# Small-table one-hot lookup moved to three bf16 parts: table splitting across the Scalar and Vector engines, the bf16 one-hot ring, and the semaphores that tie them to the PE

A Trainium2 kernel in raw Bass, reviewed for correctness before it was run.

## The reference

~~~python
import numpy as np
import jax
import jax.numpy as jnp
def _softmax(x, axis=-1):
    return jax.nn.softmax(x, axis=axis)
def _gelu(x):
    return jax.nn.gelu(x, approximate=True)
def _silu(x):
    return jax.nn.silu(x)
def _sigmoid(x):
    return jax.nn.sigmoid(x)
def _layernorm(x, axis=-1, eps=1e-05):
    m = jnp.mean(x, axis=axis, keepdims=True)
    v = jnp.var(x, axis=axis, keepdims=True)
    return (x - m) / jnp.sqrt(v + eps)
def _scatter_add(tgt, idx, src, axis=0):
    return tgt.at[idx].add(src)
def _segment_sum(src, seg, n):
    return jax.ops.segment_sum(src, seg, n)
kernel_name = 'mk_dlrm_tower_d1_rec_r8_503080'
def setup_inputs(seed: int=0):
    np.random.seed(seed)
    _w = jnp.asarray
    def _rec_inputs():
        import jax
        import jax.numpy as jnp
        _tk = jax.random.key(seed)
        dense_ctx = jax.random.normal(jax.random.fold_in(_tk, 190), (512, 16), jnp.float32)
        ids = jnp.stack([jax.random.randint(jax.random.fold_in(_tk, 200 + f), (512,), 0, v, jnp.int32) for f, v in enumerate([1000, 12500, 12500, 1000, 12500, 12500, 125000, 12500, 12500, 12500, 1000, 12500, 1250, 1000, 1250, 1250, 12500, 12500, 125000, 1000, 12500, 1250, 1000, 1000, 1250, 12500, 12500, 12500, 1000, 1000, 1250, 1000, 1250, 1000, 1000, 1000, 12500, 1250, 12500, 1000])], axis=1)
        tbl_0 = 0.05 * jax.random.normal(jax.random.fold_in(_tk, 500 + 0), (1000, 64), jnp.float32)
        tbl_1 = 0.05 * jax.random.normal(jax.random.fold_in(_tk, 500 + 1), (12500, 64), jnp.float32)
        tbl_2 = 0.05 * jax.random.normal(jax.random.fold_in(_tk, 500 + 2), (12500, 64), jnp.float32)
        tbl_3 = 0.05 * jax.random.normal(jax.random.fold_in(_tk, 500 + 3), (1000, 64), jnp.float32)
        tbl_4 = 0.05 * jax.random.normal(jax.random.fold_in(_tk, 500 + 4), (12500, 64), jnp.float32)
        tbl_5 = 0.05 * jax.random.normal(jax.random.fold_in(_tk, 500 + 5), (12500, 64), jnp.float32)
        tbl_6 = 0.05 * jax.random.normal(jax.random.fold_in(_tk, 500 + 6), (125000, 64), jnp.float32)
        tbl_7 = 0.05 * jax.random.normal(jax.random.fold_in(_tk, 500 + 7), (12500, 64), jnp.float32)
        tbl_8 = 0.05 * jax.random.normal(jax.random.fold_in(_tk, 500 + 8), (12500, 64), jnp.float32)
        tbl_9 = 0.05 * jax.random.normal(jax.random.fold_in(_tk, 500 + 9), (12500, 64), jnp.float32)
        tbl_10 = 0.05 * jax.random.normal(jax.random.fold_in(_tk, 500 + 10), (1000, 64), jnp.float32)
        tbl_11 = 0.05 * jax.random.normal(jax.random.fold_in(_tk, 500 + 11), (12500, 64), jnp.float32)
        tbl_12 = 0.05 * jax.random.normal(jax.random.fold_in(_tk, 500 + 12), (1250, 64), jnp.float32)
        tbl_13 = 0.05 * jax.random.normal(jax.random.fold_in(_tk, 500 + 13), (1000, 64), jnp.float32)
        tbl_14 = 0.05 * jax.random.normal(jax.random.fold_in(_tk, 500 + 14), (1250, 64), jnp.float32)
        tbl_15 = 0.05 * jax.random.normal(jax.random.fold_in(_tk, 500 + 15), (1250, 64), jnp.float32)
        tbl_16 = 0.05 * jax.random.normal(jax.random.fold_in(_tk, 500 + 16), (12500, 64), jnp.float32)
        tbl_17 = 0.05 * jax.random.normal(jax.random.fold_in(_tk, 500 + 17), (12500, 64), jnp.float32)
        tbl_18 = 0.05 * jax.random.normal(jax.random.fold_in(_tk, 500 + 18), (125000, 64), jnp.float32)
        tbl_19 = 0.05 * jax.random.normal(jax.random.fold_in(_tk, 500 + 19), (1000, 64), jnp.float32)
        tbl_20 = 0.05 * jax.random.normal(jax.random.fold_in(_tk, 500 + 20), (12500, 64), jnp.float32)
        tbl_21 = 0.05 * jax.random.normal(jax.random.fold_in(_tk, 500 + 21), (1250, 64), jnp.float32)
        tbl_22 = 0.05 * jax.random.normal(jax.random.fold_in(_tk, 500 + 22), (1000, 64), jnp.float32)
        tbl_23 = 0.05 * jax.random.normal(jax.random.fold_in(_tk, 500 + 23), (1000, 64), jnp.float32)
        tbl_24 = 0.05 * jax.random.normal(jax.random.fold_in(_tk, 500 + 24), (1250, 64), jnp.float32)
        tbl_25 = 0.05 * jax.random.normal(jax.random.fold_in(_tk, 500 + 25), (12500, 64), jnp.float32)
        tbl_26 = 0.05 * jax.random.normal(jax.random.fold_in(_tk, 500 + 26), (12500, 64), jnp.float32)
        tbl_27 = 0.05 * jax.random.normal(jax.random.fold_in(_tk, 500 + 27), (12500, 64), jnp.float32)
        tbl_28 = 0.05 * jax.random.normal(jax.random.fold_in(_tk, 500 + 28), (1000, 64), jnp.float32)
        tbl_29 = 0.05 * jax.random.normal(jax.random.fold_in(_tk, 500 + 29), (1000, 64), jnp.float32)
        tbl_30 = 0.05 * jax.random.normal(jax.random.fold_in(_tk, 500 + 30), (1250, 64), jnp.float32)
        tbl_31 = 0.05 * jax.random.normal(jax.random.fold_in(_tk, 500 + 31), (1000, 64), jnp.float32)
        tbl_32 = 0.05 * jax.random.normal(jax.random.fold_in(_tk, 500 + 32), (1250, 64), jnp.float32)
        tbl_33 = 0.05 * jax.random.normal(jax.random.fold_in(_tk, 500 + 33), (1000, 64), jnp.float32)
        tbl_34 = 0.05 * jax.random.normal(jax.random.fold_in(_tk, 500 + 34), (1000, 64), jnp.float32)
        tbl_35 = 0.05 * jax.random.normal(jax.random.fold_in(_tk, 500 + 35), (1000, 64), jnp.float32)
        tbl_36 = 0.05 * jax.random.normal(jax.random.fold_in(_tk, 500 + 36), (12500, 64), jnp.float32)
        tbl_37 = 0.05 * jax.random.normal(jax.random.fold_in(_tk, 500 + 37), (1250, 64), jnp.float32)
        tbl_38 = 0.05 * jax.random.normal(jax.random.fold_in(_tk, 500 + 38), (12500, 64), jnp.float32)
        tbl_39 = 0.05 * jax.random.normal(jax.random.fold_in(_tk, 500 + 39), (1000, 64), jnp.float32)
        _rk = jax.random.fold_in(_tk, 7)
        W_top1 = 0.0354441 * jax.random.normal(jax.random.fold_in(_tk, 801), (796, 512), jnp.float32)
        W_top2 = 0.0441942 * jax.random.normal(jax.random.fold_in(_tk, 802), (512, 256), jnp.float32)
        W_top3 = 0.0625 * jax.random.normal(jax.random.fold_in(_tk, 803), (256, 1), jnp.float32)
        b_top1 = jnp.zeros((512,), jnp.float32)
        b_top2 = jnp.zeros((256,), jnp.float32)
        return (dense_ctx, ids, tbl_0, tbl_1, tbl_2, tbl_3, tbl_4, tbl_5, tbl_6, tbl_7, tbl_8, tbl_9, tbl_10, tbl_11, tbl_12, tbl_13, tbl_14, tbl_15, tbl_16, tbl_17, tbl_18, tbl_19, tbl_20, tbl_21, tbl_22, tbl_23, tbl_24, tbl_25, tbl_26, tbl_27, tbl_28, tbl_29, tbl_30, tbl_31, tbl_32, tbl_33, tbl_34, tbl_35, tbl_36, tbl_37, tbl_38, tbl_39, W_top1, b_top1, W_top2, b_top2, W_top3)
    dense_ctx, ids, tbl_0, tbl_1, tbl_2, tbl_3, tbl_4, tbl_5, tbl_6, tbl_7, tbl_8, tbl_9, tbl_10, tbl_11, tbl_12, tbl_13, tbl_14, tbl_15, tbl_16, tbl_17, tbl_18, tbl_19, tbl_20, tbl_21, tbl_22, tbl_23, tbl_24, tbl_25, tbl_26, tbl_27, tbl_28, tbl_29, tbl_30, tbl_31, tbl_32, tbl_33, tbl_34, tbl_35, tbl_36, tbl_37, tbl_38, tbl_39, W_top1, b_top1, W_top2, b_top2, W_top3 = _rec_inputs()
    def _L0_rec_setup():
        import jax, jax.numpy as jnp
        import numpy as np
        def _pair_indices(num_fields):
            i_idx, j_idx = np.triu_indices(num_fields, k=1)
            return (jnp.asarray(i_idx), jnp.asarray(j_idx))
        key = jax.random.key(seed)
        k1, k2 = jax.random.split(key)
        B, F, D = (256, 40, 64)
        P = F * (F - 1) // 2
        x = jax.random.normal(k1, (B, F, D), dtype=jnp.float32)
        W = jax.random.normal(k2, (P, D, D), dtype=jnp.float32) * (1.0 / np.sqrt(D))
        return {'x': x, 'W': W}
    _L0_rec_all = _L0_rec_setup()
    _L0_rec_in = {k: v for k, v in _L0_rec_all.items() if k in ('W',)}
    del _L0_rec_all
    return {'dense_ctx': dense_ctx, 'ids': ids, 'tbl_0': tbl_0, 'tbl_1': tbl_1, 'tbl_2': tbl_2, 'tbl_3': tbl_3, 'tbl_4': tbl_4, 'tbl_5': tbl_5, 'tbl_6': tbl_6, 'tbl_7': tbl_7, 'tbl_8': tbl_8, 'tbl_9': tbl_9, 'tbl_10': tbl_10, 'tbl_11': tbl_11, 'tbl_12': tbl_12, 'tbl_13': tbl_13, 'tbl_14': tbl_14, 'tbl_15': tbl_15, 'tbl_16': tbl_16, 'tbl_17': tbl_17, 'tbl_18': tbl_18, 'tbl_19': tbl_19, 'tbl_20': tbl_20, 'tbl_21': tbl_21, 'tbl_22': tbl_22, 'tbl_23': tbl_23, 'tbl_24': tbl_24, 'tbl_25': tbl_25, 'tbl_26': tbl_26, 'tbl_27': tbl_27, 'tbl_28': tbl_28, 'tbl_29': tbl_29, 'tbl_30': tbl_30, 'tbl_31': tbl_31, 'tbl_32': tbl_32, 'tbl_33': tbl_33, 'tbl_34': tbl_34, 'tbl_35': tbl_35, 'tbl_36': tbl_36, 'tbl_37': tbl_37, 'tbl_38': tbl_38, 'tbl_39': tbl_39, 'W_top1': W_top1, 'b_top1': b_top1, 'W_top2': W_top2, 'b_top2': b_top2, 'W_top3': W_top3, 'L0_rec_W': _L0_rec_in['W']}
def reference(dense_ctx, ids, tbl_0, tbl_1, tbl_2, tbl_3, tbl_4, tbl_5, tbl_6, tbl_7, tbl_8, tbl_9, tbl_10, tbl_11, tbl_12, tbl_13, tbl_14, tbl_15, tbl_16, tbl_17, tbl_18, tbl_19, tbl_20, tbl_21, tbl_22, tbl_23, tbl_24, tbl_25, tbl_26, tbl_27, tbl_28, tbl_29, tbl_30, tbl_31, tbl_32, tbl_33, tbl_34, tbl_35, tbl_36, tbl_37, tbl_38, tbl_39, W_top1, b_top1, W_top2, b_top2, W_top3, L0_rec_W):
    import jax
    import jax.numpy as jnp
    def _L0_rec_ref(x, W):
        import jax, jax.numpy as jnp
        import numpy as np
        def _pair_indices(num_fields):
            i_idx, j_idx = np.triu_indices(num_fields, k=1)
            return (jnp.asarray(i_idx), jnp.asarray(j_idx))
        B, F, D = x.shape
        i_idx, j_idx = _pair_indices(F)
        vi = x[:, i_idx, :]
        vj = x[:, j_idx, :]
        viW = jnp.einsum('bpd,pde->bpe', vi, W)
        out = jnp.einsum('bpe,bpe->bp', viW, vj)
        return out
    e = jnp.stack([tbl_0[ids[:, 0]], tbl_1[ids[:, 1]], tbl_2[ids[:, 2]], tbl_3[ids[:, 3]], tbl_4[ids[:, 4]], tbl_5[ids[:, 5]], tbl_6[ids[:, 6]], tbl_7[ids[:, 7]], tbl_8[ids[:, 8]], tbl_9[ids[:, 9]], tbl_10[ids[:, 10]], tbl_11[ids[:, 11]], tbl_12[ids[:, 12]], tbl_13[ids[:, 13]], tbl_14[ids[:, 14]], tbl_15[ids[:, 15]], tbl_16[ids[:, 16]], tbl_17[ids[:, 17]], tbl_18[ids[:, 18]], tbl_19[ids[:, 19]], tbl_20[ids[:, 20]], tbl_21[ids[:, 21]], tbl_22[ids[:, 22]], tbl_23[ids[:, 23]], tbl_24[ids[:, 24]], tbl_25[ids[:, 25]], tbl_26[ids[:, 26]], tbl_27[ids[:, 27]], tbl_28[ids[:, 28]], tbl_29[ids[:, 29]], tbl_30[ids[:, 30]], tbl_31[ids[:, 31]], tbl_32[ids[:, 32]], tbl_33[ids[:, 33]], tbl_34[ids[:, 34]], tbl_35[ids[:, 35]], tbl_36[ids[:, 36]], tbl_37[ids[:, 37]], tbl_38[ids[:, 38]], tbl_39[ids[:, 39]]], axis=1)
    z = _L0_rec_ref(e, L0_rec_W)
    z = z.reshape(z.shape[0], -1)
    h = jnp.concatenate([z, dense_ctx], axis=1)
    h = jnp.maximum(h @ W_top1 + b_top1, 0.0)
    h = jnp.maximum(h @ W_top2 + b_top2, 0.0)
    y = h @ W_top3
    return y
_drawn_inputs = setup_inputs
def setup_inputs(seed=0):
    import zlib
    import numpy as np
    out = dict(_drawn_inputs(seed))
    spreads = {'b_top1': (0.0, 0.1), 'b_top2': (0.0, 0.1)}
    factors = {}
    for name, (base, spread) in spreads.items():
        noise = np.random.default_rng([zlib.crc32(name.encode()), seed]).standard_normal(out[name].shape)
        drawn = base * np.exp(spread * noise) if base else spread * noise
        out[name] = jnp.asarray(drawn.astype(out[name].dtype))
    for name, factor in factors.items():
        out[name] = (out[name] * factor).astype(out[name].dtype)
    return out
~~~

## The kernel before

This version passed the check below.

~~~python
from contextlib import ExitStack
import numpy as np
import concourse.bass as bass
from concourse import mybir
F32 = mybir.dt.float32
I32 = mybir.dt.int32
ALU = mybir.AluOpType
ACT = mybir.ActivationFunctionType
P = 128
B = 512
BT = B // P
F = 40
D = 64
NB = F // 2
DENSE = 16
H1, H2 = 512, 256
M1, M2 = H1 // P, H2 // P
NQ = NB // 2
SMALL = 1000
TC = -(-SMALL // P)
SMALL_BLOCKS = [0, 1, 3, 5]
NSM = len(SMALL_BLOCKS)
GATHERED = [k for k in range(NB) if k not in SMALL_BLOCKS]
LO, HI = 0, 1
def slots_in_order():
    slots = []
    for k in range(NB):
        slots += [("unit", k, q, h) for q in range(k // 2) for h in (LO, HI)]
        if k % 2:
            slots += [("cell", k, k // 2, 0), ("diag", k, k // 2, 0)]
    return slots
SLOTS = slots_in_order()
NS = len(SLOTS)
AT = {s: n for n, s in enumerate(SLOTS)}
FIRST_SLOT = [0] + [next(n for n, s in enumerate(SLOTS) if s[1] == k) for k in range(1, NB)]
QUAD_END = [AT["diag", 2 * m + 1, m, 0] for m in range(NQ)]
W_AT = {n: at for at, n in enumerate(n for n, s in enumerate(SLOTS) if s[0] != "diag")}
PIECE = 8
NP = -(-len(W_AT) // PIECE)
PIECE_LAST = [max(n for n, at in W_AT.items() if at // PIECE == q) for q in range(NP)]
RW = 5
FOLDED = {6: 3, 7: 4, 8: 6, 9: 9}
FOLDS_AFTER = [0] * 22 + [2, 2, 2, 2, 2, 3, 1, 3, 7, 0]
def batches_in_order():
    out = []
    for m in range(NQ):
        units = [(k, q) for k in (2 * m, 2 * m + 1) for q in range(m)]
        n = FOLDED.get(m, 0)
        for j in range(m):
            out.append(("units", m, units[2 * j:2 * j + 2], (j + 1) * n // m > j * n // m))
        out.append(("quad", m, [], False))
    return out
BATCHES = batches_in_order()
NBATCH = len(BATCHES)
FOLDS = [u for what, m, us, folded in BATCHES if folded for u in us]
PR, UR = 20, 3
GR, XR = 4, 4
OHR = 7
def outputs(b):
    what, m, units, folded = BATCHES[b]
    out = []
    for k, q in units:
        for a in range(2):
            halves = [(AT["unit", k, q, h], a) for h in ((LO,) if folded else (LO, HI))]
            out.append((halves, [(2 * k + a, 4 * q + f) for f in range(4)]))
    if what == "quad":
        for a in range(2):
            out.append(([(AT["cell", 2 * m + 1, m, 0], a)], [(4 * m + a, 4 * m + 2 + f) for f in range(2)]))
        out.append(([(AT["diag", 2 * m + 1, m, 0], 0)], [(4 * m + 2, 4 * m + 3), (4 * m, 4 * m + 1)]))
    return out
def places():
    out, bank, used = [], 0, [0] * 4
    for b in range(NBATCH):
        widths = [len(pairs) for _, pairs in outputs(b)]
        if any(u + w > 32 for u, w in zip(used, widths)):
            bank, used = bank + 1, [0] * 4
        out.append((bank, used[:len(widths)]))
        for g, w in enumerate(widths):
            used[g] += w
    return out
PLACES = places()
NZ = PLACES[-1][0] + 1
BANK_END = [max(b for b in range(NBATCH) if PLACES[b][0] == t) for t in range(NZ)]
OPENS = {(t, g): min(b for b in range(NBATCH) if PLACES[b][0] == t and len(PLACES[b][1]) > g)
         for t in range(NZ) for g in range(4)}
CLOSES = {(t, g): max(b for b in range(NBATCH) if PLACES[b][0] == t and len(PLACES[b][1]) > g)
          for t in range(NZ) for g in range(4)}
def batch_last(b):
    what, m, units, _ = BATCHES[b]
    return AT[("unit",) + tuple(units[-1]) + (HI,)] if units else QUAD_END[m]
SLOT_BATCH = {}
for _b in range(NBATCH):
    what, m, units, _ = BATCHES[_b]
    for _u in units:
        SLOT_BATCH[AT[("unit",) + _u + (LO,)]] = SLOT_BATCH[AT[("unit",) + _u + (HI,)]] = _b
    if what == "quad":
        SLOT_BATCH[QUAD_END[m] - 1] = SLOT_BATCH[QUAD_END[m]] = _b
def groups():
    out = []
    for b in range(NBATCH):
        if b and len(out[-1]) == 1 and PLACES[b][0] == PLACES[b - 1][0]:
            out[-1].append(b)
        else:
            out.append([b])
    return out
GROUPS = groups()
LAG = 3
FOLD_LAG = 10
def sum_slots():
    at = [max(batch_last(b) + (FOLD_LAG if BATCHES[b][3] else LAG) for b in g) for g in GROUPS]
    return [min(max(at[:n + 1]), NS) for n in range(len(GROUPS))]
SUM_SLOT = sum_slots()
def sum_slot(group):
    return SUM_SLOT[GROUPS.index(group)]
BANK_END_SLOT = [next(sum_slot(g) for g in GROUPS if b in g) for b in BANK_END]
DENSE_ROW = (NZ - 1) * P + P - DENSE
PRODS = [0]
for _s in SLOTS:
    PRODS.append(PRODS[-1] + (2 if _s[0] == "diag" else 1))
def item_slot(k):
    if k < 2:
        return 0
    return max(FIRST_SLOT[k] - (1 if k < 4 else 2), FIRST_SLOT[k - 1])
def look_up_slot(k):
    return 0 if k < 4 else item_slot(k) - 2
W1_AT = 12
WARM = 5
def program(nc, ids, ids_small, small, row_of, w_cell, w_diag, tables, w1, w2, w3, b1, b2, dense, ident, sel, sel4, out):
    with ExitStack() as ctx:
        def sb(name, shape, dt=F32):
            return ctx.enter_context(nc.sbuf_tensor(name, shape, dt))
        def psum(name, shape):
            return ctx.enter_context(nc.psum_tensor(name, shape, F32))
        def sem(name):
            return ctx.enter_context(nc.semaphore(name))
        ids_sb = sb("ids_sb", [P, BT, F], I32)
        gath = sb("gath", [P, GR, BT, 2, D])
        xt = sb("xt", [P, XR, B])
        xq = sb("xq", [P, NQ, 2, B])
        row_sb = sb("row_sb", [P, TC])
        w_ring = sb("w_ring", [P, RW, PIECE * P])
        wd_sb = sb("wd_sb", [P, NB // 2, D])
        prod = sb("prod", [P, PR, 2, B])
        ident_sb = sb("ident_sb", [P, P])
        sel_sb = sb("sel_sb", [P, 62])
        sel4_sb = sb("sel4_sb", [P, 60])
        w3_sb = sb("w3_sb", [P, M2])
        b1_sb = sb("b1_sb", [P, M1])
        b2_sb = sb("b2_sb", [P, M2])
        late = sb("late", [P, 2 * NZ * B + M1 * H2])
        one_hot = xq[:, NQ - OHR:NQ, :, :]
        z_sb = late[:, 0:NZ * B].rearrange("p (t n) -> p t n", n=B)
        w1_sb = late[:, NZ * B:2 * NZ * B].rearrange("p (t n) -> p t n", n=H1)
        w2_sb = late[:, 2 * NZ * B:].rearrange("p (t n) -> p t n", n=H2)
        small_sb = late[:, 0:2 * NSM * TC * D].rearrange("p (f c d) -> p f c d", c=TC, d=D)
        ids_bc = late[:, 2 * NSM * TC * D:2 * NSM * (TC * D + B)].bitcast(I32).rearrange("p (f n) -> p f n", n=B)
        h1_sb = prod[:, 0:2, :, :].rearrange("p a c n -> p (a c) n")
        h2_sb = prod[:, 2, :, :]
        y_sb = prod[0:1, 3, 0, :]
        zeros = prod[:, PR - 1, :, :]
        u = psum("u", [P, UR, 2, B])
        xp = psum("xp", [P, B])
        zp = psum("zp", [P, B])
        h1_ps = [u[:, (NS - 3 + m // 2) % UR, m % 2, :] for m in range(M1)]
        h2_ps, y_ps = u[:, (NS - 1) % UR, :, :], xp[0:1, :]
        warm_ready = sem("warm_ready")
        ids_in = sem("ids_in")
        row_in = sem("row_in")
        small_in = [sem(f"small_in{s}") for s in range(NSM)]
        small_first_in = sem("small_first_in")
        ids_bc_in = [sem(f"ids_bc_in{s}") for s in range(NSM)]
        ident_in = sem("ident_in")
        sel_in = sem("sel_in")
        diag_in = sem("diag_in")
        w_in = [sem(f"w_in{r}") for r in range(RW)]
        tower_in = sem("tower_in")
        gathered = [sem(f"gathered{r}") for r in range(GR)]
        hot_ready = sem("hot_ready")
        hot_used = sem("hot_used")
        item_done = sem("item_done")
        x_ready = sem("x_ready")
        xq_ready = sem("xq_ready")
        u_filled = sem("u_filled")
        prod_ready = sem("prod_ready")
        folded = sem("folded")
        summed = sem("summed")
        z_ready = sem("z_ready")
        h1_mm = sem("h1_mm")
        h1_act = sem("h1_act")
        h1_dve = sem("h1_dve")
        h2_mm = sem("h2_mm")
        h2_act = sem("h2_act")
        h2_dve = sem("h2_dve")
        y_mm = sem("y_mm")
        y_ready = sem("y_ready")
        stored = sem("stored")
        block = ctx.enter_context(nc.Block())
        @block.sync
        def _(sp):
            def load_small(s):
                sp.dma_start(ids_bc[:, 2 * s:2 * s + 2, :],
                             ids_small[:, 2 * s:2 * s + 2, :]).then_inc(ids_bc_in[s], 16)
                sp.dma_start(small_sb[:, 2 * s:2 * s + 2, :, :],
                             small[:, 2 * s:2 * s + 2, :, :]).then_inc(small_in[s], 16)
            def load_w(q):
                if q >= RW:
                    sp.wait_ge(u_filled, PIECE_LAST[q - RW] + 1)
                sp.dma_start(w_ring[:, q % RW, :], w_cell[q]).then_inc(w_in[q % RW], 16)
            sp.dma_start(ids_sb[:, :, :], ids).then_inc(ids_in, 16)
            sp.dma_start(ids_bc[:, 0:2, :], ids_small[:, 0:2, :]).then_inc(ids_bc_in[0], 16)
            sp.dma_start(small_sb[:, 0:2, 0:TC // 2, :], small[:, 0:2, 0:TC // 2, :]).then_inc(small_first_in, 16)
            sp.dma_start(small_sb[:, 0:2, TC // 2:TC, :], small[:, 0:2, TC // 2:TC, :]).then_inc(small_in[0], 16)
            sp.dma_start(ident_sb[:, :], ident).then_inc(ident_in, 16)
            load_small(1)
            load_w(0)
            sp.dma_start(sel_sb[:, :], sel).then_inc(sel_in, 16)
            sp.dma_start(sel4_sb[:, :], sel4).then_inc(sel_in, 16)
            sp.dma_start(wd_sb[:, :, :], w_diag).then_inc(diag_in, 16)
            sp.wait_ge(gathered[0], 16 * 2 * BT)
            load_small(2)
            for q in range(1, NP):
                g, half = 1 + (q - 1) // 2, (q - 1) % 2
                if g < len(GATHERED):
                    sp.wait_ge(gathered[g % GR], 16 * BT * (2 * (g // GR) + 1 + half))
                load_w(q)
                if q == 2:
                    load_small(3)
                if q == W1_AT:
                    sp.wait_ge(item_done, SMALL_BLOCKS[-1] + 1)
                    sp.dma_start(w1_sb, w1).then_inc(tower_in, 16)
                    sp.dma_start(w2_sb, w2).then_inc(tower_in, 16)
                    sp.dma_start(w3_sb[:, :], w3).then_inc(tower_in, 16)
                    sp.dma_start(b1_sb[:, :], b1).then_inc(tower_in, 16)
                    sp.dma_start(b2_sb[:, :], b2).then_inc(tower_in, 16)
                    sp.dma_start(z_sb[P - DENSE:P, NZ - 1, :], dense).then_inc(tower_in, 16)
            sp.wait_ge(y_ready, 1)
            sp.dma_start(out, y_sb).then_inc(stored, 16)
            sp.wait_ge(stored, 16)
        @block.gpsimd
        def _(pool):
            def gather(g, half):
                k = GATHERED[g]
                f = 2 * k + half
                if half == 0 and g:
                    pool.wait_ge(gathered[(g - 1) % GR], 16 * 2 * BT * ((g - 1) // GR + 1))
                if half == 0 and g >= GR:
                    pool.wait_ge(item_done, GATHERED[g - GR] + 1)
                if half and g:
                    pool.wait_ge(gathered[g % GR], 16 * BT * (2 * (g // GR) + 1))
                for t in range(BT):
                    pool.indirect_dma_start(
                        gath[:, g % GR, t, half, :], None, tables[f],
                        bass.IndirectOffsetOnAxis(ap=ids_sb[:, t, f:f + 1], axis=0),
                    ).then_inc(gathered[g % GR], 16)
            def fold(k, q):
                lo, hi = AT["unit", k, q, LO], AT["unit", k, q, HI]
                pool.wait_ge(prod_ready, PRODS[hi + 1])
                pool.tensor_tensor(prod[:, lo % PR, :, :], prod[:, lo % PR, :, :], prod[:, hi % PR, :, :],
                                   ALU.add).then_inc(folded, 1)
            pool.wait_ge(ids_in, 16)
            done = 0
            for g in range(len(GATHERED)):
                for half in range(2):
                    gather(g, half)
                    for k, q in FOLDS[done:done + FOLDS_AFTER[2 * g + half]]:
                        fold(k, q)
                    done += FOLDS_AFTER[2 * g + half]
            for k, q in FOLDS[done:]:
                fold(k, q)
        @block.scalar
        def _(act):
            act.dma_start(row_sb[:, :], row_of).then_inc(row_in, 16)
            def take_sums(t):
                act.wait_ge(summed, BANK_END[t] + 1)
                act.activation(z_sb[:, t, :], zp[:, :], ACT.Copy).then_inc(z_ready, 1)
            for k in range(NB):
                for t in range(NZ - 1):
                    if k and item_slot(k - 1) <= BANK_END_SLOT[t] < item_slot(k):
                        take_sums(t)
                act.wait_ge(item_done, k + 1)
                if k >= XR:
                    act.wait_ge(prod_ready, PRODS[QUAD_END[(k - XR) // 2] + 1])
                act.activation(xt[:, k % XR, :], xp[:, :], ACT.Copy).then_inc(x_ready, 1)
                act.wait_ge(x_ready, k + 1)
                for h in range(2):
                    for half in range(2):
                        to, of = 64 * (k % 2) + 32 * half, 64 * half + 32 * h
                        act.activation(xq[to:to + 32, k // 2, h, :], xt[of:of + 32, k % XR, :],
                                       ACT.Copy).then_inc(xq_ready, 1)
            for t in range(NZ - 1):
                if BANK_END_SLOT[t] >= item_slot(NB - 1):
                    take_sums(t)
            act.wait_ge(summed, NBATCH)
            act.activation(z_sb[0:P - DENSE, NZ - 1, :], zp[0:P - DENSE, :], ACT.Copy).then_inc(z_ready, 1)
            act.wait_ge(tower_in, 16 * 6)
            for m in range(0, M1, 2):
                act.wait_ge(h1_mm, m + 1)
                act.activation(h1_sb[:, m, :], h1_ps[m], ACT.Relu,
                               bias=b1_sb[:, m:m + 1]).then_inc(h1_act, 1)
            act.wait_ge(h2_mm, 1)
            act.activation(h2_sb[:, 0, :], h2_ps[:, 0, :], ACT.Relu,
                           bias=b2_sb[:, 0:1]).then_inc(h2_act, 1)
            act.wait_ge(y_mm, 1)
            act.activation(y_sb, y_ps, ACT.Copy).then_inc(y_ready, 1)
        @block.tensor
        def _(pe):
            def form_item(k):
                if k:
                    pe.wait_ge(x_ready, k)
                if k in GATHERED:
                    g = GATHERED.index(k)
                    pe.wait_ge(ident_in, 16)
                    pe.wait_ge(gathered[g % GR], 16 * 2 * BT * (g // GR + 1))
                    for t in range(BT):
                        rows = gath[:, g % GR, t, :, :].rearrange("p a d -> p (a d)")
                        mm = pe.transpose(xp[:, t * P:(t + 1) * P], rows, ident_sb[:, :])
                    mm.then_inc(item_done, 1)
                    return
                s = SMALL_BLOCKS.index(k)
                if s == 0:
                    pe.wait_ge(small_first_in, 16)
                else:
                    pe.wait_ge(small_in[s], 16)
                for c in range(TC):
                    if s == 0 and c == TC // 2:
                        pe.wait_ge(small_in[0], 16)
                    pe.wait_ge(hot_ready, TC * s + c + 1)
                    for half in range(2):
                        mm = pe.matmul(xp[half * D:half * D + D, :], small_sb[:, 2 * s + half, c, :],
                                       one_hot[:, (TC * s + c) % OHR, half, :], start=c == 0, stop=c == TC - 1)
                    if c < TC - 1:
                        mm.then_inc(hot_used, 1)
                mm.then_inc(item_done, 1)
            def fill(n):
                what, k, m, h = SLOTS[n]
                if n >= UR:
                    pe.wait_ge(prod_ready, PRODS[n - UR + 1])
                if what == "diag":
                    pe.wait_ge(diag_in, 16)
                    pe.wait_ge(x_ready, k + 1)
                    pe.matmul(u[D:P, n % UR, 0, :], wd_sb[0:D, m, :], xt[0:D, (k - 1) % XR, :], start=True, stop=True)
                    pe.matmul(u[0:D, n % UR, 1, :], wd_sb[D:P, m, :], xt[D:P, k % XR, :],
                              start=True, stop=True).then_inc(u_filled, 1)
                    return
                q, at = divmod(W_AT[n], PIECE)
                if at == 0:
                    pe.wait_ge(w_in[q % RW], 16 * (q // RW + 1))
                moving = k if what == "unit" else k - 1
                if n in FIRST_SLOT:
                    pe.wait_ge(x_ready, moving + 1)
                for a in range(2):
                    rows = slice(a * D, a * D + D)
                    mm = pe.matmul(u[:, n % UR, a, :], w_ring[rows, q % RW, at * P:(at + 1) * P],
                                   xt[rows, moving % XR, :], start=True, stop=True)
                mm.then_inc(u_filled, 1)
            def sum_batch(b):
                what, m, units, is_folded = BATCHES[b]
                bank, rows = PLACES[b]
                if bank > 0 and b == BANK_END[bank - 1] + 1:
                    pe.wait_ge(z_ready, bank)
                if b == 0:
                    pe.wait_ge(sel_in, 32)
                pe.wait_ge(prod_ready, PRODS[batch_last(b) + 1])
                if is_folded:
                    pe.wait_ge(folded, FOLDS.index(units[-1]) + 1)
                outs = outputs(b)
                rounds = len(outs[0][0])
                for r in range(rounds):
                    for g, (halves, pairs) in enumerate(outs):
                        n, a = halves[r]
                        s = rows[g]
                        column = sel4_sb[:, 28 - s:60 - s] if len(pairs) == 4 else sel_sb[:, 30 - s:62 - s]
                        mm = pe.matmul(zp[32 * g:32 * g + 32, :], column, prod[:, n % PR, a, :],
                                       start=r == 0 and b == OPENS[bank, g],
                                       stop=r == rounds - 1 and b == CLOSES[bank, g])
                mm.then_inc(summed, 1)
            def top_tile(t):
                pe.wait_ge(z_ready, t + 1)
                for m in range(M1):
                    if t == 0:
                        pe.wait_ge(prod_ready, PRODS[NS - 2 + m // 2])
                    mm = pe.matmul(h1_ps[m], w1_sb[:, t, m * P:(m + 1) * P], z_sb[:, t, :],
                                   start=t == 0, stop=t == NZ - 1)
                    if t == NZ - 1:
                        mm.then_inc(h1_mm, 1)
            pe.wait_ge(warm_ready, 1)
            for _ in range(WARM):
                pe.matmul(u[:, 0, 0, :], zeros[:, 0, 0:P], zeros[:, 1, :], start=True, stop=True)
            for n in range(NS):
                for k in range(NB):
                    if item_slot(k) == n:
                        form_item(k)
                fill(n)
                for group in GROUPS:
                    if sum_slot(group) == n:
                        for b in group:
                            sum_batch(b)
            pe.wait_ge(tower_in, 16 * 6)
            for t in range(NZ - 2):
                top_tile(t)
            for group in GROUPS:
                if sum_slot(group) == NS:
                    for b in group:
                        sum_batch(b)
            for t in range(NZ - 2, NZ):
                top_tile(t)
            for t in range(M1):
                if t % 2 == 0:
                    pe.wait_ge(h1_act, t // 2 + 1)
                else:
                    pe.wait_ge(h1_dve, t // 2 + 1)
                for m in range(M2):
                    mm = pe.matmul(h2_ps[:, m, :], w2_sb[:, t, m * P:(m + 1) * P], h1_sb[:, t, :],
                                   start=t == 0, stop=t == M1 - 1)
                    if t == M1 - 1:
                        mm.then_inc(h2_mm, 1)
            pe.wait_ge(h2_act, 1)
            pe.matmul(y_ps, w3_sb[:, 0:1], h2_sb[:, 0, :], start=True, stop=False)
            pe.wait_ge(h2_dve, 1)
            pe.matmul(y_ps, w3_sb[:, 1:2], h2_sb[:, 1, :], start=False, stop=True).then_inc(y_mm, 1)
        @block.vector
        def _(dve):
            def look_up(s):
                for c in range(TC):
                    h = TC * s + c
                    if h >= OHR:
                        s0, c0 = divmod(h - OHR, TC)
                        if c0 == TC - 1:
                            dve.wait_ge(item_done, SMALL_BLOCKS[s0] + 1)
                        else:
                            dve.wait_ge(hot_used, (TC - 1) * s0 + c0 + 1)
                    if c == 0:
                        dve.wait_ge(ids_bc_in[s], 16)
                    dve.tensor_scalar(one_hot[:, h % OHR, :, :], ids_bc[:, 2 * s:2 * s + 2, :], row_sb[:, c:c + 1],
                                      None, ALU.is_equal).then_inc(hot_ready, 1)
            def multiply(n):
                what, k, m, h = SLOTS[n]
                dve.wait_ge(u_filled, n + 1)
                if n >= PR:
                    dve.wait_ge(summed, SLOT_BATCH[n - PR] + 1)
                if what == "diag":
                    dve.tensor_tensor(prod[D:P, n % PR, 0, :], u[D:P, n % UR, 0, :], xt[D:P, (k - 1) % XR, :],
                                      ALU.mult).then_inc(prod_ready, 1)
                    dve.tensor_tensor(prod[0:D, n % PR, 0, :], u[0:D, n % UR, 1, :], xt[0:D, k % XR, :],
                                      ALU.mult).then_inc(prod_ready, 1)
                    return
                if what == "unit":
                    if k == 2 * m + 2:
                        dve.wait_ge(xq_ready, 8 * (m + 1))
                    x = xq[:, m, h, :]
                else:
                    dve.wait_ge(x_ready, k + 1)
                    x = xt[:, k % XR, :]
                x = x.unsqueeze(1).broadcast_to([P, 2, B])
                dve.tensor_tensor(prod[:, n % PR, :, :], u[:, n % UR, :, :], x, ALU.mult).then_inc(prod_ready, 1)
            dve.memset(zeros, 0.0).then_inc(warm_ready, 1)
            dve.wait_ge(row_in, 16)
            for n in range(NS):
                for s, k in enumerate(SMALL_BLOCKS):
                    if look_up_slot(k) == n:
                        look_up(s)
                multiply(n)
            dve.wait_ge(tower_in, 16 * 6)
            for m in range(1, M1, 2):
                dve.wait_ge(h1_mm, m + 1)
                dve.tensor_scalar(h1_sb[:, m, :], h1_ps[m], b1_sb[:, m:m + 1], 0.0,
                                  ALU.add, ALU.max).then_inc(h1_dve, 1)
            dve.wait_ge(h2_mm, 2)
            dve.tensor_scalar(h2_sb[:, 1, :], h2_ps[:, 1, :], b2_sb[:, 1:2], 0.0,
                              ALU.add, ALU.max).then_inc(h2_dve, 1)
def pair_number(order, i, j):
    a, b = sorted((order[i], order[j]))
    return a * F - a * (a + 1) // 2 + b - a - 1, order[i] > order[j]
def pair_weight(w, order, i, j):
    n, swapped = pair_number(order, i, j)
    return w[n].T if swapped else w[n]
def cell_weights(w, order):
    got = np.zeros((NP, P, PIECE, P), w.dtype)
    for n, at in W_AT.items():
        what, k, m, h = SLOTS[n]
        for a in range(2):
            to = got[at // PIECE, a * D:a * D + D, at % PIECE]
            if what == "unit":
                for f in range(4):
                    to[:, 32 * f:32 * f + 32] = pair_weight(w, order, 2 * k + a, 4 * m + f)[:, 32 * h:32 * h + 32]
            else:
                for half in range(2):
                    to[:, half * D:half * D + D] = pair_weight(w, order, 4 * m + a, 4 * m + 2 + half)
    return got.reshape(NP, P, PIECE * P)
def diag_weights(w, order):
    got = np.zeros((P, NB // 2, D), w.dtype)
    for m in range(NB // 2):
        got[:D, m] = pair_weight(w, order, 4 * m, 4 * m + 1)
        got[D:, m] = pair_weight(w, order, 4 * m + 3, 4 * m + 2)
    return got
def top_rows(w, order):
    got = np.zeros((NZ * P, w.shape[1]), w.dtype)
    for b in range(NBATCH):
        bank, rows = PLACES[b]
        for g, (_, pairs) in enumerate(outputs(b)):
            for c, pair in enumerate(pairs):
                got[bank * P + 32 * g + rows[g] + c] = w[pair_number(order, *pair)[0]]
    got[DENSE_ROW:DENSE_ROW + DENSE] = w[F * (F - 1) // 2:]
    return tiles(got)
def tiles(w):
    return np.ascontiguousarray(w.reshape(-1, P, w.shape[1]).transpose(1, 0, 2))
def kernel(**inputs):
    import concourse.bacc as bacc
    from concourse.bass_utils import run_bass_kernel_spmd
    x = {name: np.asarray(a) for name, a in inputs.items()}
    sel = np.zeros((P, 62), np.float32)
    sel[:D, 30] = 1
    sel[D:, 31] = 1
    sel4 = np.zeros((P, 60), np.float32)
    for f in range(4):
        sel4[32 * f:32 * f + 32, 28 + f] = 1
    small_fields = [2 * k + half for k in SMALL_BLOCKS for half in range(2)]
    sizes = [x[f"tbl_{f}"].shape[0] for f in range(F)]
    first = [f for f in range(F) if sizes[f] == SMALL][:2 * NSM]
    rest = iter([f for f in range(F) if f not in first])
    order = [first[small_fields.index(f)] if f in small_fields else next(rest) for f in range(F)]
    ids = x["ids"][:, order]
    small = np.zeros((2 * NSM, TC * P, D), np.float32)
    for n, f in enumerate(first):
        small[n, :SMALL] = x[f"tbl_{f}"]
    data = {
        "ids": np.ascontiguousarray(ids.reshape(BT, P, F).transpose(1, 0, 2)),
        "ids_small": np.ascontiguousarray(ids[:, small_fields].T),
        "small": np.ascontiguousarray(small.reshape(2 * NSM, TC, P, D).transpose(2, 0, 1, 3)),
        "row_of": np.arange(TC * P, dtype=np.float32).reshape(TC, P).T.copy(),
        "w_cell": cell_weights(x["L0_rec_W"], order),
        "w_diag": diag_weights(x["L0_rec_W"], order),
        "w_top1": top_rows(x["W_top1"], order),
        "w_top2": tiles(x["W_top2"]),
        "w_top3": np.ascontiguousarray(x["W_top3"].reshape(M2, P).T),
        "b_top1": np.ascontiguousarray(x["b_top1"].reshape(M1, P).T),
        "b_top2": np.ascontiguousarray(x["b_top2"].reshape(M2, P).T),
        "dense": np.ascontiguousarray(x["dense_ctx"].T),
        "ident": np.eye(P, dtype=np.float32),
        "sel": sel,
        "sel4": sel4,
    }
    for f in order:
        if f not in first:
            data[f"tbl_{f}"] = x[f"tbl_{f}"]
    nc = bacc.Bacc("TRN2", target_bir_lowering=False, num_devices=1)
    arrays, aps = {}, {}
    for name, a in data.items():
        arrays[f"in_{name}"] = a
        aps[name] = nc.dram_tensor(f"in_{name}", a.shape, mybir.dt.from_np(a.dtype), kind="ExternalInput").ap()
    out = nc.dram_tensor("y", (B, 1), F32, kind="ExternalOutput").ap()
    ids_small = aps["ids_small"].unsqueeze(0).broadcast_to([P, 2 * NSM, B])
    program(nc, aps["ids"], ids_small, aps["small"], aps["row_of"],
            [aps["w_cell"][q] for q in range(NP)], aps["w_diag"], [aps.get(f"tbl_{f}") for f in order],
            aps["w_top1"], aps["w_top2"], aps["w_top3"], aps["b_top1"], aps["b_top2"], aps["dense"],
            aps["ident"], aps["sel"], aps["sel4"], out.rearrange("b o -> o b"))
    return run_bass_kernel_spmd(nc, [arrays], core_ids=[0]).results[0]["y"]
~~~

## The change

For small blocks 1, 3 and 5, the one-hot lookup should run as bf16 matmuls in place of fp32 ones without losing fp32 accuracy. Each table is cut into three bf16 parts: the Scalar engine rounds the table, the Vector engine subtracts to leave a remainder, the Scalar engine rounds that, and the Vector engine writes the last remainder. The PE accumulates the three products in PSUM against a bf16 one-hot. The parts live in `prod` slots that the products do not reach until later, so no SBUF is added, and block 0 stays in fp32 so that it can start at once.

~~~diff
--- before.py
+++ after.py
@@ -2,8 +2,9 @@
 import numpy as np
 import concourse.bass as bass
 from concourse import mybir
 F32 = mybir.dt.float32
+BF16 = mybir.dt.bfloat16
 I32 = mybir.dt.int32
 ALU = mybir.AluOpType
 ACT = mybir.ActivationFunctionType
 P = 128
@@ -54,8 +55,9 @@
 NBATCH = len(BATCHES)
 FOLDS = [u for what, m, us, folded in BATCHES if folded for u in us]
 PR, UR = 20, 3
 GR, XR = 4, 4
+PARTS = 3
 OHR = 7
 def outputs(b):
     what, m, units, folded = BATCHES[b]
     out = []
@@ -148,8 +150,12 @@
         b1_sb = sb("b1_sb", [P, M1])
         b2_sb = sb("b2_sb", [P, M2])
         late = sb("late", [P, 2 * NZ * B + M1 * H2])
         one_hot = xq[:, NQ - OHR:NQ, :, :]
+        one_hot16 = one_hot.bitcast(BF16)
+        parts = [None] + [prod[:, PR - 2 - 2 * s:PR - 2 * s, :, :].rearrange("p a c n -> p (a c n)").bitcast(BF16)
+                          [:, 0:PARTS * 2 * TC * D].rearrange("p (t f c d) -> p t f c d", t=PARTS, f=2, c=TC)
+                          for s in range(1, NSM)]
         z_sb = late[:, 0:NZ * B].rearrange("p (t n) -> p t n", n=B)
         w1_sb = late[:, NZ * B:2 * NZ * B].rearrange("p (t n) -> p t n", n=H1)
         w2_sb = late[:, 2 * NZ * B:].rearrange("p (t n) -> p t n", n=H2)
         small_sb = late[:, 0:2 * NSM * TC * D].rearrange("p (f c d) -> p f c d", c=TC, d=D)
@@ -174,8 +180,10 @@
         diag_in = sem("diag_in")
         w_in = [sem(f"w_in{r}") for r in range(RW)]
         tower_in = sem("tower_in")
         gathered = [sem(f"gathered{r}") for r in range(GR)]
+        part_ready = sem("part_ready")
+        rest_ready = sem("rest_ready")
         hot_ready = sem("hot_ready")
         hot_used = sem("hot_used")
         item_done = sem("item_done")
         x_ready = sem("x_ready")
@@ -272,9 +280,17 @@
             act.dma_start(row_sb[:, :], row_of).then_inc(row_in, 16)
             def take_sums(t):
                 act.wait_ge(summed, BANK_END[t] + 1)
                 act.activation(z_sb[:, t, :], zp[:, :], ACT.Copy).then_inc(z_ready, 1)
+            def cut(s):
+                of = small_sb[:, 2 * s:2 * s + 2, :, :]
+                act.wait_ge(small_in[s], 16)
+                act.activation(parts[s][:, 0, :, :, :], of, ACT.Copy).then_inc(part_ready, 1)
+                act.wait_ge(rest_ready, s)
+                act.activation(parts[s][:, 1, :, :, :], of, ACT.Copy).then_inc(part_ready, 1)
             for k in range(NB):
+                if k < NSM - 1:
+                    cut(k + 1)
                 for t in range(NZ - 1):
                     if k and item_slot(k - 1) <= BANK_END_SLOT[t] < item_slot(k):
                         take_sums(t)
                 act.wait_ge(item_done, k + 1)
@@ -319,16 +335,20 @@
                 s = SMALL_BLOCKS.index(k)
                 if s == 0:
                     pe.wait_ge(small_first_in, 16)
                 else:
-                    pe.wait_ge(small_in[s], 16)
+                    pe.wait_ge(part_ready, 3 * s)
                 for c in range(TC):
                     if s == 0 and c == TC // 2:
                         pe.wait_ge(small_in[0], 16)
                     pe.wait_ge(hot_ready, TC * s + c + 1)
-                    for half in range(2):
-                        mm = pe.matmul(xp[half * D:half * D + D, :], small_sb[:, 2 * s + half, c, :],
-                                       one_hot[:, (TC * s + c) % OHR, half, :], start=c == 0, stop=c == TC - 1)
+                    h = (TC * s + c) % OHR
+                    for part in range(PARTS if s else 1):
+                        for half in range(2):
+                            table = parts[s][:, part, half, c, :] if s else small_sb[:, half, c, :]
+                            rows = one_hot16[:, h, half, 0:B] if s else one_hot[:, h, half, :]
+                            mm = pe.matmul(xp[half * D:half * D + D, :], table, rows, start=c == 0 and part == 0,
+                                           stop=c == TC - 1 and (part == PARTS - 1 or not s))
                     if c < TC - 1:
                         mm.then_inc(hot_used, 1)
                 mm.then_inc(item_done, 1)
             def fill(n):
@@ -420,9 +440,17 @@
             pe.matmul(y_ps, w3_sb[:, 1:2], h2_sb[:, 1, :], start=False, stop=True).then_inc(y_mm, 1)
         @block.vector
         def _(dve):
             def look_up(s):
+                of = small_sb[:, 2 * s:2 * s + 2, :, :]
+                if s:
+                    dve.wait_ge(part_ready, 3 * s - 2)
+                    dve.tensor_tensor(of, of, parts[s][:, 0, :, :, :], ALU.subtract).then_inc(rest_ready, 1)
                 for c in range(TC):
+                    if s and c == 2:
+                        dve.wait_ge(part_ready, 3 * s - 1)
+                        dve.tensor_tensor(parts[s][:, 2, :, :, :], of, parts[s][:, 1, :, :, :],
+                                          ALU.subtract).then_inc(part_ready, 1)
                     h = TC * s + c
                     if h >= OHR:
                         s0, c0 = divmod(h - OHR, TC)
                         if c0 == TC - 1:
@@ -430,9 +458,10 @@
                         else:
                             dve.wait_ge(hot_used, (TC - 1) * s0 + c0 + 1)
                     if c == 0:
                         dve.wait_ge(ids_bc_in[s], 16)
-                    dve.tensor_scalar(one_hot[:, h % OHR, :, :], ids_bc[:, 2 * s:2 * s + 2, :], row_sb[:, c:c + 1],
+                    to = one_hot16[:, h % OHR, :, 0:B] if s else one_hot[:, h % OHR, :, :]
+                    dve.tensor_scalar(to, ids_bc[:, 2 * s:2 * s + 2, :], row_sb[:, c:c + 1],
                                       None, ALU.is_equal).then_inc(hot_ready, 1)
             def multiply(n):
                 what, k, m, h = SLOTS[n]
                 dve.wait_ge(u_filled, n + 1)
~~~

## The check

The check is the build for the chip, then a run in the instruction-level simulator with its race detector on. The run must end, and the outputs must be finite and agree with the reference within bounds. The ways it can end:

A. it passes
B. a data race: two accesses to the same memory (SBUF, PSUM or DRAM) that nothing orders, a PSUM bank conflict among them
C. a semaphore race: a wait that different increments can meet, or an increment or clear that is not ordered with a wait and can change what the wait sees
D. deadlock or hang: instructions wait on each other for ever, whether the build finds the cycle, the simulator stops, or the run times out
E. NaN or inf turns up in an output or on the way
F. wrong values: finite, but they differ from the reference by more than the check allows
G. a read of memory that was never written or still holds another tile's data, or an access out of bounds
H. the build refuses the kernel: no space, an operand or instruction that the hardware rules do not allow, or a check of the builder such as low-precision accumulation
I. the chip stops the program with an error

## The review, before the run

**Slots, worked out.** Blocks 1, 2, 3, 4 and 5 start at slots 0, 2, 4, 8 and 12. `item_slot` gives 0, 0, 1, 3, 6, 10 for k = 0..5. `look_up_slot(k)` is 0 for k = 0, 1, 3, and `item_slot(5) - 2` = 8 for k = 5. So DVE runs `look_up(0..2)` before `multiply(0)`, and `look_up(3)` only after `multiply(7)`.

**Least trusted place: `cut` inside the Scalar loop.** `if k < NSM - 1: cut(k + 1)` puts `cut(3)` at the head of trip k=2, before item 2 is copied to `xt`. `cut` is not free-running: its middle line is `act.wait_ge(rest_ready, s)`. The chain for s=3 is:
- `rest_ready` reaches 3 only from the first subtract of `look_up(3)`, at DVE slot 8.
- DVE must first finish `look_up(2)`. Its c=7 has h=23, and h-7=16 is (2,0), so it waits for `hot_used >= 15`. That is the first chunk of `form_item(3)` on the PE, at n=3.
- Before that, `fill(2)` at n=2 is a unit of block 2 with `n in FIRST_SLOT`, so it runs `pe.wait_ge(x_ready, 3)`.
- The third `x_ready` is the `xt` copy of Scalar trip k=2, which stands after `cut(3)`.

ACT therefore waits on DVE, DVE on PE, and PE on ACT. Even without the one-hot ring, `multiply(2)` needs `u_filled >= 3`, which is the same `fill(2)`. No timing opens the cycle, since each of the three counts has a single source.

`cut(1)` and `cut(2)` do not close such a cycle. Their subtracts are in the slot-0 look-ups, and the ring waits ahead of them need only `form_item(0)` and `form_item(1)`.

**`part_ready` has two incrementing engines.** Per s, ACT adds two and DVE adds one. PE waits `3 * s`.
- For s=1 the intended third increment is DVE's `parts[1][:, 2]`.
- ACT's first copy of `cut(2)` needs, after `cut(1)`, only `item_done >= 1` and `small_in[2]`. Neither is ordered after that DVE write.
- So `part_ready >= 3` can be met by the wrong increment, and PE could read an unwritten part. In likely timing DVE arrives first, but nothing orders the two.
- s=2 has the same defect at 6, though PE never gets there. At 9 all increments are needed.
- DVE's own waits, 3s-2 and 3s-1, are exact.

This could be reported as a semaphore race before the hang if the detector stops the run as soon as it sees the stray increment.

**Checked and found safe.**
- `small_sb`: the DMA is ordered to ACT by `small_in[s]`, ACT's read to the in-place subtract by `part_ready`, and the subtract to ACT's second read by `rest_ready`. DVE's second read comes after ACT's second copy.
- `parts` for s = 1, 2, 3 occupy `prod` 16–17, 14–15 and 12–13. `zeros` is slot 19. `multiply(12)` waits for `u_filled >= 13`, after `form_item(5)` at n=10. Folds come much later.
- Sizes: 2048 fp32 words hold 4096 bf16 elements, and 3·2·8·64 = 3072 are used.
- One-hot ring: the bf16 view uses 512 of 1024 elements per half, and writer and reader use the same slice.
- PSUM: the two halves lie in different quadrants of `xp`. Start is at c=0, part 0 and stop is at the last part, so the Trainium skill's PSUM page on accumulation groups is respected.
- Matmul operands are both bf16 with fp32 output. The bf16 writes go to SBUF, not PSUM.
- Numerics: both subtractions are exact in fp32, and three bf16 parts cover about 24 bits. A 0/1 one-hot is exact in bf16.
- `small_in[3]` does arrive: it depends only on gathers that do not wait on items, and on `load_w(2)` with q < RW.

The cycle is certain; the only doubt is whether the detector speaks before the run stalls.

A 1%, B 4%, C 34%, D 55%, E 1%, F 1%, G 2%, H 2%, I 0%

Forecast: D

## The result

The version failed with a semaphore race.

~~~text
SemaphoreRace: Activation (I-675) increments semaphore 125:part_ready from 3 to 4 and is not ordered after PE (I-890)'s wait for it >= 3, which can be met by DVE (I-2298) (incremented it to 3) and also by this update: on hardware the wait may pass after either.
~~~

## The repair

A later version passed the same check. Against the failing version:

~~~diff
--- before.py
+++ after.py
@@ -57,6 +57,7 @@
 PR, UR = 20, 3
 GR, XR = 4, 4
 PARTS = 3
+CUT_AT = {0: 1, 1: 2, 5: 3}
 OHR = 7
 def outputs(b):
     what, m, units, folded = BATCHES[b]
@@ -181,7 +182,9 @@
         w_in = [sem(f"w_in{r}") for r in range(RW)]
         tower_in = sem("tower_in")
         gathered = [sem(f"gathered{r}") for r in range(GR)]
-        part_ready = sem("part_ready")
+        hi_ready = sem("hi_ready")
+        mid_ready = sem("mid_ready")
+        lo_ready = sem("lo_ready")
         rest_ready = sem("rest_ready")
         hot_ready = sem("hot_ready")
         hot_used = sem("hot_used")
@@ -284,12 +287,12 @@
             def cut(s):
                 of = small_sb[:, 2 * s:2 * s + 2, :, :]
                 act.wait_ge(small_in[s], 16)
-                act.activation(parts[s][:, 0, :, :, :], of, ACT.Copy).then_inc(part_ready, 1)
+                act.activation(parts[s][:, 0, :, :, :], of, ACT.Copy).then_inc(hi_ready, 1)
                 act.wait_ge(rest_ready, s)
-                act.activation(parts[s][:, 1, :, :, :], of, ACT.Copy).then_inc(part_ready, 1)
+                act.activation(parts[s][:, 1, :, :, :], of, ACT.Copy).then_inc(mid_ready, 1)
             for k in range(NB):
-                if k < NSM - 1:
-                    cut(k + 1)
+                if k in CUT_AT:
+                    cut(CUT_AT[k])
                 for t in range(NZ - 1):
                     if k and item_slot(k - 1) <= BANK_END_SLOT[t] < item_slot(k):
                         take_sums(t)
@@ -336,7 +339,7 @@
                 if s == 0:
                     pe.wait_ge(small_first_in, 16)
                 else:
-                    pe.wait_ge(part_ready, 3 * s)
+                    pe.wait_ge(lo_ready, s)
                 for c in range(TC):
                     if s == 0 and c == TC // 2:
                         pe.wait_ge(small_in[0], 16)
@@ -443,13 +446,13 @@
             def look_up(s):
                 of = small_sb[:, 2 * s:2 * s + 2, :, :]
                 if s:
-                    dve.wait_ge(part_ready, 3 * s - 2)
+                    dve.wait_ge(hi_ready, s)
                     dve.tensor_tensor(of, of, parts[s][:, 0, :, :, :], ALU.subtract).then_inc(rest_ready, 1)
                 for c in range(TC):
                     if s and c == 2:
-                        dve.wait_ge(part_ready, 3 * s - 1)
+                        dve.wait_ge(mid_ready, s)
                         dve.tensor_tensor(parts[s][:, 2, :, :, :], of, parts[s][:, 1, :, :, :],
-                                          ALU.subtract).then_inc(part_ready, 1)
+                                          ALU.subtract).then_inc(lo_ready, 1)
                     h = TC * s + c
                     if h >= OHR:
                         s0, c0 = divmod(h - OHR, TC)
~~~

## Which parts matter

Each of these was run through the same check:

- only the part of the repair at lines 60 to 60 (from `OHR = 7`) of the failing version: failed with a semaphore race, as before

## Why

**The fault.** `part_ready` is raised by two engines, and the PE waits on its total. The intended count is:

| Value | Engine | Where |
|---|---|---|
| 1 | ACT | `cut(1)`, part 0 |
| 2 | ACT | `cut(1)`, part 1 |
| 3 | DVE | `look_up(1)` at `c == 2`, part 2 |
| 4 | ACT | `cut(2)`, part 0 |

The PE's `pe.wait_ge(part_ready, 3 * s)` waits for 3 only when s = 1, which is `form_item(1)`. So that is the wait in the message.

DVE's second increment needs `part_ready >= 5`, so the DVE update to 3 is its first, the one for part 2 of s = 1. ACT had made two by then. Its update from 3 to 4 is therefore its third, the first copy of `cut(2)`.

That copy stands in Scalar trip k=1. Before it come the waits of `cut(1)`, which need no more of DVE than its first subtract, then `item_done >= 1`, which belongs to `form_item(0)`, and `small_in[2]`. None of these is ordered after the PE's wait or after DVE's part 2 write. If the copy came first, 1 + 1 + 1 would make 3 without part 2, and the PE would pass. In the simulated run DVE came first. The detector objects because the other order is equally allowed.

**A second fault lies behind it.**
- ACT: in trip k=2, the wait of `cut(3)` for `rest_ready >= 3` stands before that trip's `x_ready` increment.
- PE: `fill(2)` waits for `x_ready >= 3`, and stands before the first chunk of `form_item(3)`.
- DVE: the last chunk of `look_up(2)` waits for `hot_used >= 15`, and stands before `look_up(3)`, which raises `rest_ready` to 3.

ACT waits for DVE, DVE for that chunk on PE, and PE for ACT. By code order no run could get past this. It lies one Scalar trip after the reported increment, and no run above shows it.

**The repair.** `lo_ready` removes the reported race. It is raised by DVE alone, and `pe.wait_ge(lo_ready, s)` can be met only by the part 2 write of table s. DVE makes that write after waiting for `hi_ready` and `mid_ready`, so parts 0 and 1 are covered as well. This is a cure: the wait now names the write that the PE needs.

It also removes the same defect at 6, where the first copy of `cut(3)` could stand in for part 2 of s = 2. Separating `hi_ready` from `mid_ready` is not essential. ACT raises both in program order, so one semaphore with waits 2s−1 and 2s should also serve (not run).

`CUT_AT` has nothing to do with the message, since `cut(2)` stays in trip k=1. Its use in `if k in CUT_AT:` moves `cut(3)` to trip k=5. By then the copies of trips 2 to 4 are already issued, so PE and DVE can reach slot 8 and `look_up(3)`. That cures the cycle.

**What the part run shows.** The line at 60 alone defines a dictionary that nothing reads, and the race stayed. That is expected, and it says nothing about the use of `CUT_AT`.

**Not settled.** The split of semaphores without the new trips should stall (not run). The new trips with one `part_ready` should still race (not run). Only the whole repair is shown to pass.

## On a chip

By the code, the PE could pass its wait before part 2 of table 1 is written, then multiply whatever those `prod` bytes hold and give a wrong item 1. The window looks narrow (not measured), because the stray increment must first wait for `item_done >= 1` and `small_in[2]`. The Trainium skill's DMA page describes the same kind of harm, where increments of a later transfer fill the count meant for an earlier one. The chip would in any case hang at `cut(3)`, by code order alone; neither outcome was run on a chip.

## The review in hindsight

The review named the cause and chose another letter. Its paragraph on `part_ready` gives the wait and the stray increment that the tool names. It says that nothing orders that increment after DVE's write, where the tool says after the PE's wait, and it even adds "In likely timing DVE arrives first, but nothing orders the two."

The step that went wrong is the choice of which fault speaks first: "the only doubt is whether the detector speaks before the run stalls." That was left as a guess, with 55% on D and 34% on C. The Scalar loop largely answers it. The stray increment is the first copy of `cut(2)`, at the head of trip k=1. The wait that closes the cycle is in `cut(3)`, at the head of trip k=2. ACT runs in order, so the simulated run must execute the stray increment before it can stall.

What remained was whether the detector judges an increment when it happens or only when the wrong one wins, and whether the build finds the cycle. The result shows that it objects with DVE first.

The deadlock trace itself holds: the slot numbers, the ring wait at 15 and the `x_ready` wait of `fill(2)` all check out, and the repair moves `cut(3)`. "At 9 all increments are needed" is also right.

## What to carry to other kernels

When two engines raise one semaphore and a third waits on the sum, ask for each wait whether another set of increments reaches the same number. If so, give each engine's step its own semaphore and let the consumer wait on the last one in the chain, after checking that this last step waits for every earlier one, directly or through the steps between; where it does not, the consumer waits for those left out as well. The detector reported the fault here although the right increment arrived first. When two faults are found, place both in one engine's program order before deciding which will be reported.
